# A change to a kernel

A Trainium2 kernel in raw Bass. Each change is traced through the code before it is run; then its result is given, and at the end why.

## The inputs

From the reference program:

~~~python
kernel_name = 'mk_gnn_ffn_d2_gnn_r32_5b02e3'
~~~

The reference program's inputs, by name, type and shape:

~~~text
x: float32 [96, 1024]
src: int32 [3072]
dst: int32 [3072]
edge_type_5: int32 [3072]
L0_gnn_edge_type_weights: float32 [4]
L0_gnn_wq: float32 [1024, 1024]
L0_gnn_bq: float32 [1024]
L0_gnn_wk: float32 [1024, 1024]
L0_gnn_bk: float32 [1024]
L0_gnn_wv: float32 [1024, 1024]
L0_gnn_bv: float32 [1024]
L0_gnn_wiq: float32 [1024, 1024]
L0_gnn_biq: float32 [1024]
L0_gnn_wik: float32 [1024, 1024]
L0_gnn_bik: float32 [1024]
L0_gnn_wiv: float32 [1024, 1024]
L0_gnn_biv: float32 [1024]
L0_gnn_wo: float32 [1024, 1024]
L0_gnn_bo: float32 [1024]
L0_ffn_centroid: float32 [8, 1024]
L0_ffn_Wg: float32 [8, 1024, 2736]
L0_ffn_bg: float32 [8, 2736]
L0_ffn_W1: float32 [8, 1024, 2736]
L0_ffn_b1: float32 [8, 2736]
L0_ffn_W2: float32 [8, 2736, 1024]
L0_ffn_b2: float32 [8, 1024]
L1_gnn_W: float32 [1024, 1024]
L1_gnn_b: float32 [1024]
L1_ffn_rhs: float32 [1024, 1024]
~~~

## The kernel

This version passes the check below. Parts that the changes do not touch are left out, as marked.

~~~python
import numpy as np
import concourse.bass as bass
from concourse import mybir
from contextlib import ExitStack
def gnn_moe_gcn_int8_kernel(nc, x_in, src_in, dst_in, etype_in, etw_in,
                            wq, bq, wk, bk, wv, bv, wiq, biq, wik, bik, wiv, biv, wo, bo,
                            centroid, Wg, bg, W1, b1, W2, b2, gcn_w, gcn_b, rhs_in, out):
    F32, BF16, I32 = mybir.dt.float32, mybir.dt.bfloat16, mybir.dt.int32
    ALU, ACT, AX = mybir.AluOpType, mybir.ActivationFunctionType, mybir.AxisListType
    P = 128
    N, D = x_in.shape
    KD = D // P
    HALF = D // 2
    HC = HALF // P
    NE, _, FF = Wg.shape
    FC = -(-FF // P)
    CW = [min(P, FF - P * c) for c in range(FC)]
    EDGES = src_in.shape[0]
    EC = EDGES // P
    DH = 64
    HEADS = D // DH
    NTYPES = etw_in.shape[0]
    LN_EPS, NEG, INT8_MAX = 1e-5, -1e30, 127.0
# ... lines 24 to 43 stand in the diff
    HSLOTS = 4
    WT2_SLOT, EARLY_SLOT = 4, 6
    LOAD_ORDER = [LQ, LIQ, LK, LIK, LV, LG, LIV, LO]
    SECOND = (LIQ, LIK, LIV, LO)
    LAST = {s: max(range(s, HALVES, HSLOTS)) for s in range(HSLOTS)}
    QUADRANT_OUT = (LQ, LK, LV)
    Q, B = 4, 32
    QF = D // Q
    TGROUPS = []
    def add_groups(name, n, first=0):
        for k in range(n):
            TGROUPS.append(((name, k), first if first == "a" else "va"[(first + k) % 2]))
    add_groups("x0", 2)
    add_groups("cols", 1, "a")
    add_groups("edges", 1, "a")
    for m in (LG, LO):
        for hf in range(2):
            add_groups(("w", m, hf), KD, "a")
    add_groups("probs", 4)
    add_groups("x1", 2)
    add_groups("we", 1)
    add_groups("q", 2)
    TINDEX = {name: i for i, (name, _) in enumerate(TGROUPS)}
    TB = 4
    def taken(i):
        who = TGROUPS[i][1]
        return who, sum(w == who for _, w in TGROUPS[:i + 1])
    VECTORS = [bq, biq, bk, bik, bv, biv]
    C_BG = len(VECTORS) * KD
    C_B1 = C_BG + NE * FC
    C_CEN = C_B1 + NE * FC
    NCOLS = C_CEN + KD * NE
    ctx = ExitStack()
    with ctx:
        def sb(name, shape, dt=F32):
# ... lines 79 to 84 stand in the diff
        x = sb("x", [N, D])
# ... lines 86 to 94 stand in the diff
        adjT = sb("adjT", [N, N])
        dinv = sb("dinv", [N, 1])
        ones = sb("ones", [P, P])
        stats = sb("stats", [N, 12])
        mv = sb("mv", [N, 4])
        dev = sb("dev", [N, 1])
        sc = sb("sc", [N, 8])
        at = {"arena": 0, "ring": 0}
        places = {"arena": arena[:, :], "ring": ring[:, EARLY_SLOT:SLOTS, :].rearrange("p s n -> p (s n)")}
        def carve(rows, n, dt=F32, place="arena"):
            words = n if dt != BF16 else -(-n // 2)
            v = places[place][0:rows, at[place]:at[place] + words]
            at[place] += words
            return v if dt == F32 else v.bitcast(dt)
        def chunked(v, n):
            return v.rearrange("p (k n) -> p k n", n=n)
# ... lines 111 to 114 left out
        b2_sb = carve(NE, D)
# ... lines 116 to 123 left out
        end = at["arena"]
        S = chunked(carve(N, HEADS * N, place="ring"), N)
# ... lines 126 to 144 left out
        junk = chunked(carve(P, 4 * P, BF16), P)
        dup = carve(P, EC)
        code = chunked(carve(P, 2 * EC), EC)
        etw = carve(N, NTYPES)
        spw = chunked(carve(N, 3 * NTYPES), NTYPES)
        mx = chunked(carve(N, 3 * HEADS), HEADS)
        dist = chunked(carve(N, 8 * NE), NE)
        cmp = carve(N, 3 * NE * NE).rearrange("p (a e f) -> p a e f", e=NE, f=NE)
        weT = carve(NE, N)
        csq = carve(NE, 2)
        at["arena"] = 0
        rhs_q = chunked(carve(P, KD * D, BF16), D)
        rblk = chunked(carve(P, KD * P), P)
        rscale = carve(P, D)
# ... lines 159 to 165 stand in the diff
        qf = ring[0:N, 4, 0:D]
        qb = ring[0:N, 4, D:D + D // 2].bitcast(BF16)
        qT = chunked(ring[:, 4, 2 * D:2 * D + KD * N // 2].bitcast(BF16), N)
# ... lines 169 to 175 stand in the diff
        s_edges = sem("s_edges")
        s_rows = sem("s_rows")
        s_small = sem("s_small")
        s_gcnb = sem("s_gcnb")
        s_rblk = sem("s_rblk")
        s_wt = sem("s_wt")
        s_full = [sem(f"s_full{s}") for s in range(SLOTS)]
        s_t = sem("s_t")
        s_tv = sem("s_tv")
        s_ta = sem("s_ta")
        s_o = sem("s_o")
        s_od = sem("s_od")
        s_s = sem("s_s")
        s_sd = sem("s_sd")
# ... lines 190 to 199 left out
        s_spe = sem("s_spe")
        s_spv = sem("s_spv")
        s_sub = sem("s_sub")
        s_exp = sem("s_exp")
        s_prob = sem("s_prob")
        s_adj = sem("s_adj")
        s_csq = sem("s_csq")
        s_xsq = sem("s_xsq")
        s_gd = sem("s_gd")
# ... lines 209 to 235 stand in the diff
        def half_loads(i):
            return Q if LOAD_ORDER[i // 2] <= LIV else 1
        def half_loaded(i):
            return 16 * sum(half_loads(j) for j in range(i % HSLOTS, i + 1, HSLOTS))
        def wait_taken(eng, name):
            who, n = taken(TINDEX[name])
            eng.wait_ge(s_tv if who == "v" else s_ta, n)
# ... lines 243 to 248 stand in the diff
        @block.sync
        def _(sp):
            def half_freed(i):
                m, hf = LOAD_ORDER[i // 2], i % 2
                if m <= LIV:
                    sp.wait_ge(s_wt, 2 * m + hf + 1)
                else:
                    sp.wait_ge(s_t, TINDEX[(("w", m, hf), KD - 1)] + 1)
            def small_loads():
                for k, (v, t) in enumerate(((src_in, 0), (dst_in, 1), (etype_in, 2))):
                    sp.dma_start(e_int[:, t, :], v.rearrange("(c j) -> c j", j=P)).then_inc(s_edges, 16)
                sp.wait_ge(s_rows0, 2)
                for i, v in enumerate(VECTORS):
                    rows = vec_rows[i * KD:(i + 1) * KD, :]
# ... lines 263 to 265 left out
                    else:
                        sp.dma_start(rows, v.rearrange("(k j) -> k j", j=P)).then_inc(s_rows, 16)
# ... lines 268 to 272 left out
                sp.dma_start(cen, centroid).then_inc(s_rows, 16)
                sp.dma_start(etw, etw_in.partition_broadcast(N)).then_inc(s_small, 16)
                sp.dma_start(b2_sb, b2).then_inc(s_small, 16)
                sp.dma_start(bo_row, bo.partition_broadcast(1)).then_inc(s_small, 16)
            sp.dma_start(x[:, :], x_in).then_inc(s_x, 16)
            for i in range(HALVES):
                m, hf, s = LOAD_ORDER[i // 2], i % 2, i % HSLOTS
                if i >= HSLOTS:
                    half_freed(i - HSLOTS)
                if i == 2:
                    small_loads()
                if m > LIV:
                    sp.dma_start(ring[:, s, :].rearrange("p (c i) -> p c i", i=D),
                                 SQUARES[m][hf * HALF:(hf + 1) * HALF, :].rearrange("(c p) i -> p c i", p=P)
                                 ).then_inc(s_full[s], 16)
                    continue
                w = SQUARES[m].rearrange("(o b) (q i) -> q b o i", b=B, q=Q)
                dst = ring[:, s, :].rearrange("p (o i) -> p o i", i=QF)
                for q in range(Q):
# ... lines 292 to 340 stand in the diff
            sp.wait_ge(s_out, 32)
        @block.gpsimd
        def _(pool):
            chain = [0]
            def link(ins):
                chain[0] += 1
                ins.then_inc(s_pool, 1)
                pool.wait_ge(s_pool, chain[0])
            nc.gpsimd.memset(bg_rows, 0.0).then_inc(s_rows0, 1)
            nc.gpsimd.memset(b1_rows, 0.0).then_inc(s_rows0, 1)
            link(nc.gpsimd.memset(ident[:, :], 0.0))
            link(nc.gpsimd.affine_select(out=ident[:, :], in_=ident[:, :], compare_op=ALU.not_equal, fill=1.0,
                                         base=0, pattern=[[-1, P]], channel_multiplier=1))
            link(nc.gpsimd.tensor_copy(ident_b[:, :], ident[:, :]))
# ... lines 355 to 373 left out
            for e in range(NE):
                blk_q = rhs_q.rearrange("p k (b n) -> p b k n", n=P)[:, e, :, :]
                pool.wait_ge(s_rmax, e + 1)
                nc.gpsimd.partition_all_reduce(rinv[:, 1, :], rmax, P, RMAX).then_inc(s_rall, 1)
                pool.wait_ge(s_rinv, e + 1)
                nc.gpsimd.tensor_tensor(rblk, rblk, rinv[:, 0:1, :].to_broadcast([P, KD, P]),
                                        ALU.mult).then_inc(s_rq, 1)
                pool.wait_ge(s_rq, 4 * e + 1)
                nc.gpsimd.tensor_scalar(rblk, rblk, INT8_MAX, -INT8_MAX, ALU.min, ALU.max).then_inc(s_rq, 1)
                pool.wait_ge(s_rq, 4 * e + 2)
                nc.gpsimd.tensor_scalar(rblk, rblk, ROUND, ROUND, ALU.add, ALU.subtract).then_inc(s_rq, 1)
                pool.wait_ge(s_rq, 4 * e + 3)
                nc.gpsimd.tensor_copy(blk_q, rblk).then_inc(s_rq, 1)
                pool.wait_ge(s_rq, 4 * e + 4)
        @block.scalar
        def _(act):
# ... lines 390 to 392 left out
            def take(name, dst, src):
                i = TINDEX[name]
                act.wait_ge(s_t, i + 1)
                nc.scalar.copy(dst, src).then_inc(s_ta, 1)
# ... lines 397 to 403 left out
            def take_product(m, hf):
                act.wait_ge(s_o, 2 * m + hf + 1)
                if m == LIV:
                    nc.scalar.copy(v2[:, hf * HALF:(hf + 1) * HALF], obank[hf][0:N, :]).then_inc(s_od, 1)
                    return
                dst = q2T if m == LIQ else k2T if m == LIK else linT
                for c in range(HC):
                    k = hf * HC + c
                    last = nc.scalar.activation(dst[:, k, :], obank[hf][:, c * N:(c + 1) * N], ACT.Identity,
                                                bias=cols[:, m * KD + k:m * KD + k + 1])
                last.then_inc(s_od, 1)
            take(("cols", 0), cols[:, :], tbank[2][:, 0:NCOLS])
            wait_taken(act, ("cols", 0))
            for m in range(LIV):
# ... lines 418 to 421 left out
                if m == 1:
# ... lines 423 to 425 left out
                    nc.scalar.activation(spw[:, 2, :], spw[:, 1, :], ACT.Ln, bias=1.0).then_inc(s_spe, 1)
            take_weights(LG, 0)
            take_weights(LG, 1)
            act.wait_ge(s_sd, S_ADJ + 1)
# ... lines 430 to 434 left out
            take_weights(LO, 0)
            take_weights(LO, 1)
            for j in range(4):
                name = ("probs", j)
                if taken(TINDEX[name])[0] == "a":
                    take(name, PT[:, 4 * j:4 * j + 4, :],
                         tbank[TINDEX[name] % TB][0:N, 0:4 * N].rearrange("p (h n) -> p h n", n=N))
            deviation(1)
            act.wait_ge(s_ln, 2)
            nc.scalar.activation(v2, ln, ACT.Square, accum_out=sc[:, 0:1]).then_inc(s_xsq, 1)
            name = ("x1", 1)
            take(name, aT[:, HC:KD, :], tbank[TINDEX[name] % TB][:, 0:HC * N].rearrange("p (k n) -> p k n", n=N))
            act.wait_ge(s_gd, 1)
# ... lines 448 to 464 stand in the diff
                           ).then_inc(s_z, 1)
            deviation(3)
            name = ("q", 1)
            take(name, qT[:, HC:KD, :], tbank[TINDEX[name] % TB][:, :].bitcast(BF16)[:, 0:HC * N]
                 .rearrange("p (k n) -> p k n", n=N))
        @block.vector
        def _(dve):
            chain = [0]
# ... lines 473 to 476 left out
            def norm(n, dst, quadrant_order=False):
# ... lines 478 to 480 left out
                nc.vector.tensor_scalar(mv[:, 2:3], mv[:, 1:2], LN_EPS, None, ALU.add).then_inc(s_var, 1)
# ... lines 482 to 492 left out
            def take(name, dst, src):
                dve.wait_ge(s_t, TINDEX[name] + 1)
                nc.vector.tensor_copy(dst, src).then_inc(s_tv, 1)
            def chunks(v, n=N):
                return v.rearrange("p (k n) -> p k n", n=n)
# ... lines 498 to 500 left out
            def later_same_edge(j):
                dve.wait_ge(s_s, S_KEY + j + 1)
                if j:
                    dve.wait_ge(s_sd, S_KEY + j)
# ... lines 505 to 508 left out
                last.then_inc(s_sd, 1)
            def last_edges(j):
                dve.wait_ge(s_s, S_CODE + j + 1)
                nc.vector.reduce_max(best[:, j, :], sbank[(S_CODE + j) % 2][0:N, 0:4 * N]
                                     .rearrange("p (c m) -> p m c", m=N), AX.X).then_inc(s_sd, 1)
            def adjacency():
                b = sbank[S_ADJ % 2]
                dve.wait_ge(s_s, S_ADJ + 1)
                link(nc.vector.tensor_tensor(adjT[:, :], b[0:N, 0:N], ident[0:N, 0:N], ALU.add))
                nc.vector.tensor_scalar(sc[:, 1:2], b[0:N, N:N + 1], 1.0, None, ALU.add).then_inc(s_sd, 1)
            def mask_values():
                dve.wait_ge(s_spe, 2)
                link(nc.vector.scalar_tensor_tensor(etw, etw, 0.0, spw[:, 2, :], ALU.max, ALU.add))
                dve.wait_ge(s_sd, S_CODE + 6)
# ... lines 523 to 533 left out
            def scores(r):
                for par in range(2):
                    j = S_SC + 2 * r + par
                    dve.wait_ge(s_s, j + 1)
                    nc.vector.scalar_tensor_tensor(
                        S[:, 8 * r + par:8 * r + 8:2, :], chunks(sbank[j % 2][0:N, 0:4 * N]), SCALE,
                        mask.rearrange("p (a m) -> p a m", a=1).to_broadcast([N, 4, N]),
                        ALU.mult, ALU.add).then_inc(s_sd, 1)
            def heads(v):
                return v.rearrange("p (h m) -> p h m", m=1).to_broadcast([N, HEADS, N])
            def softmax_a():
                dve.wait_ge(s_sd, S_SC + 4)
                link(nc.vector.reduce_max(mx[:, 0, :], S, AX.X))
                nc.vector.tensor_tensor(S, S, heads(mx[:, 0, :]), ALU.subtract).then_inc(s_sub, 1)
            def softmax_b():
# ... lines 549 to 551 left out
                nc.vector.tensor_tensor(S, S, heads(mx[:, 2, :]), ALU.mult).then_inc(s_prob, 1)
            def side_work(f):
# ... lines 554 to 556 left out
                if f == 2:
                    dve.wait_ge(s_sd, S_KEY + 6)
                    nc.vector.scalar_tensor_tensor(code[:, 1, :], dup, 0.0, code[:, 0, :], ALU.is_equal,
                                                   ALU.mult).then_inc(s_cval, 1)
                    dve.wait_ge(s_cval, 1)
                    dve.wait_ge(s_1h, 1)
                    nc.vector.tensor_tensor(dcode, dst1h, code[:, 1, :].rearrange("p (c n) -> p c n", n=1)
                                            .to_broadcast([P, EC, N]), ALU.mult).then_inc(s_dcode, 1)
# ... lines 565 to 575 left out
            def transpose_weights(i):
# ... lines 577 to 579 left out
                dve.wait_ge(s_full[s], half_loaded(i))
                if m >= 2:
                    dve.wait_ge(s_o, 2 * (m - 2) + 2)
                nb = HALF // B
                src = ring[:, s, :].rearrange("p (o k a) -> p k o a", k=KD, a=B)
                for k in range(KD):
                    row = weights(m)[:, k, :]
                    if m in QUADRANT_OUT:
                        dst = row.rearrange("p (j r b) -> p r j b", r=Q, b=B)[:, 2 * hf:2 * hf + 2]
                        last = nc.vector.transpose(dst, src[:, k].rearrange("p (r j) a -> p r j a", r=2))
                    else:
                        dst = row[:, hf * HALF:(hf + 1) * HALF].rearrange("p (o b) -> p o b", b=B)
                        last = nc.vector.transpose(dst, src[:, k])
                last.then_inc(s_wt, 1)
            def edge_rows():
                dve.wait_ge(s_edges, 48)
                link(nc.vector.tensor_copy(e_row[:, 0:3, :], e_int))
                nc.vector.scalar_tensor_tensor(e_row[:, 3, :], e_row[:, 0, :], float(N), e_row[:, 1, :],
                                               ALU.mult, ALU.add).then_inc(s_erow, 1)
# ... lines 599 to 628 left out
            for hf in range(2):
                j = S_PV + hf
                dve.wait_ge(s_s, j + 1)
                nc.vector.tensor_tensor(outT[:, hf * HC:(hf + 1) * HC, :], chunks(sbank[j % 2][:, 0:HC * N]),
                                        cols[:, LIV * KD + hf * HC:LIV * KD + (hf + 1) * HC]
                                        .rearrange("p (k n) -> p k n", n=1).to_broadcast([P, HC, N]),
                                        ALU.add).then_inc(s_sd, 1)
            for hf in range(2):
                xs = x[:, hf * HALF:(hf + 1) * HALF]
                dve.wait_ge(s_o, 2 * LO + hf + 1)
                nc.vector.tensor_tensor(xs, xs, obank[hf][0:N, :], ALU.add).then_inc(s_od, 1)
            dve.wait_ge(s_od, 2 * LO + 2)
# ... lines 641 to 643 left out
            dve.wait_ge(s_s, S_DIST + 1)
            dve.wait_ge(s_xsq, 1)
            nc.vector.tensor_scalar(dist[:, 4, :], sbank[S_DIST % 2][0:N, 0:NE], -2.0, sc[:, 0:1],
                                    ALU.mult, ALU.add).then_inc(s_sd, 1)
            dve.wait_ge(s_sd, S_DIST + 1)
# ... lines 649 to 651 left out
            nc.vector.tensor_scalar(dist[:, 2, :], dist[:, 1, :], sc[:, 2:3], None, ALU.subtract).then_inc(s_gd, 1)
# ... lines 653 to 657 left out
            link(nc.vector.tensor_tensor(cmp[:, 1, :, :], cmp[:, 0, :, :], cmp[:, 1, :, :], ALU.add))
            link(nc.vector.reduce_sum(dist[:, 5, :], cmp[:, 1, :, :], AX.X))
            dve.wait_ge(s_ga, 2)
            link(nc.vector.scalar_tensor_tensor(dist[:, 6, :], dist[:, 5, :], 2.0, dist[:, 3, :], ALU.is_lt,
                                                ALU.mult, accum_out=sc[:, 3:4]))
            link(nc.vector.reciprocal(sc[:, 4:5], sc[:, 3:4]))
            nc.vector.tensor_scalar(dist[:, 7, :], dist[:, 6, :], sc[:, 4:5], None, ALU.mult).then_inc(s_we, 1)
            take(("we", 0), weT, tbank[TINDEX[("we", 0)] % TB][0:NE, 0:N])
            for hf in range(2):
                j = S_WE + hf
                dve.wait_ge(s_s, j + 1)
                nc.vector.tensor_copy(we_b[:, hf * 4:hf * 4 + 4, :], chunks(sbank[j % 2][:, 0:4 * N])
                                      ).then_inc(s_sd, 1)
# ... lines 671 to 710 stand in the diff
            nc.vector.tensor_copy(zT[:, 0:HC, :], chunks(sbank[j % 2][:, 0:HC * N])).then_inc(s_sd, 1)
            dve.wait_ge(s_z, 1)
            dve.wait_ge(s_s, S_ROW + 1)
            nc.vector.tensor_copy(row_sum, sbank[S_ROW % 2][0:1, 0:N]).then_inc(s_sd, 1)
            for hf in range(2):
                xs = x[:, hf * HALF:(hf + 1) * HALF]
                dve.wait_ge(s_o, O_GCN + hf + 1)
                nc.vector.scalar_tensor_tensor(xs, obank[hf][0:N, :], dinv[:, :], xs, ALU.mult,
                                               ALU.add).then_inc(s_od, 1)
            dve.wait_ge(s_od, O_GCN + 2)
            norm(3, qf)
            dve.wait_ge(s_ln, 4)
            link(nc.vector.tensor_reduce(sc[:, 5:6], qf, AX.X, ALU.max, apply_absolute_value=True))
            link(nc.vector.tensor_scalar(sc[:, 6:7], sc[:, 5:6], 1e-12, 1.0 / INT8_MAX, ALU.max, ALU.mult))
# ... lines 725 to 727 left out
            nc.vector.tensor_scalar(qb, qf, ROUND, None, ALU.subtract).then_inc(s_q, 1)
            name = ("q", 0)
            take(name, qT[:, 0:HC, :], chunks(tbank[TINDEX[name] % TB][:, :].bitcast(BF16)[:, 0:HC * N]))
            for hf in range(2):
                cut = slice(hf * HALF, (hf + 1) * HALF)
                dve.wait_ge(s_o, O_INT8 + hf + 1)
                link(nc.vector.scalar_tensor_tensor(res[:, cut], obank[hf][0:N, :], sc[:, 6:7], rscale[0:N, cut],
                                                    ALU.mult, ALU.mult))
                nc.vector.tensor_tensor(res[:, cut], res[:, cut], x[:, cut], ALU.add).then_inc(s_res, 1)
        @block.tensor
        def _(pe):
# ... lines 739 to 744 left out
            def transpose_weights(m, hf):
                i = half_index(m, hf)
                s = i % HSLOTS
                pe.wait_ge(s_full[s], half_loaded(i))
# ... lines 749 to 762 left out
            def side(j):
                if j >= 2:
                    pe.wait_ge(s_sd, j - 1)
                return sbank[j % 2]
            def product(j):
                if j >= 2:
                    pe.wait_ge(s_od, j - 1)
                return obank[j % 2]
            def linear_T(m, hf, src):
# ... lines 772 to 778 left out
                last.then_inc(s_o, 1)
            def linear_rows(b, hf, w, src, bias_l=None, bias_r=None):
# ... lines 781 to 785 left out
                last.then_inc(s_o, 1)
# ... lines 787 to 801 left out
            def spread_keys(j):
# ... lines 803 to 806 left out
                last.then_inc(s_s, 1)
            def count_edges():
# ... lines 809 to 814 left out
                last.then_inc(s_s, 1)
            def spread_codes(j):
# ... lines 817 to 820 left out
                last.then_inc(s_s, 1)
            def scores(r):
                for par in range(2):
                    b = side(S_SC + 2 * r + par)
                    rows = slice(DH * par, DH * (par + 1))
# ... lines 826 to 828 left out
                    last.then_inc(s_s, 1)
            def side_work(f):
# ... lines 831 to 847 left out
                if f == 7:
                    pe.wait_ge(s_od, 2 * LIK + 2)
# ... lines 850 to 852 left out
            for m in range(LO):
# ... lines 854 to 858 left out
                else:
                    pe.wait_ge(s_od, 2 * m)
# ... lines 861 to 877 left out
            for hf in range(2):
# ... lines 879 to 882 left out
                last.then_inc(s_s, 1)
            pe.wait_ge(s_sd, S_PV + 2)
            for k in (KD - 2, KD - 1):
                wait_taken(pe, (("w", LO, 1), k))
# ... lines 887 to 891 left out
            wait_x_stage(pe, "x1")
            pe.wait_ge(s_csq, 1)
            b = side(S_DIST)
            for k in range(KD):
                nc.tensor.matmul(b[0:N, 0:NE], aT[:, k, :], cols[:, C_CEN + k * NE:C_CEN + (k + 1) * NE],
                                 start=(k == 0), stop=False)
            nc.tensor.matmul(b[0:N, 0:NE], spread(csq[:, 0:1], N), ident[0:NE, 0:NE], start=False, stop=True).then_inc(s_s, 1)
            pe.wait_ge(s_we, 1)
            b = open_bank(("we", 0))
            nc.tensor.transpose(b[0:NE, 0:N], dist[:, 7, :], ident[0:N, 0:N]).then_inc(s_t, 1)
            wait_taken(pe, ("we", 0))
            for hf in range(2):
                b = side(S_WE + hf)
# ... lines 905 to 965 stand in the diff
                for c in range(HC):
                    k = hf * HC + c
                    last = nc.tensor.matmul(b[:, c * N:(c + 1) * N], ln_t[:, k * P:(k + 1) * P], adjT[:, :],
                                            start=True, stop=True)
                last.then_inc(s_s, 1)
            nc.tensor.matmul(side(S_ROW)[0:1, 0:N], ones[0:N, 0:1], adjT[:, :], start=True, stop=True).then_inc(s_s, 1)
            pe.wait_ge(s_z, 1)
            pe.wait_ge(s_gcnb, 16)
            pe.wait_ge(s_sd, S_Z + 2)
            for hf in range(2):
                linear_rows(product(O_GCN + hf), hf, weights(LG), zT, row_sum, gcn_row[:, hf * HALF:(hf + 1) * HALF])
# ... lines 977 to 984 left out
            pe.wait_ge(s_rq, 4 * NE)
            for hf in range(2):
# ... lines 987 to 990 left out
                last.then_inc(s_o, 1)
# ... lines 992 to 1007 left out
    for i, (shape, dtype) in enumerate(_OUTS):
# ... lines 1009 to 1014 left out
~~~

## The check

Each version is built for the chip and then run in the instruction-level simulator with its race detector on. The run must end, and the outputs must be finite and agree with the reference within bounds. A version can fail by a data race, a semaphore race, a deadlock, NaN or inf, wrong values, a read of memory that it has not written, or a refusal by the build. The simulator fills memory that was never written with NaN and refuses most reads of bytes that still belong to an earlier tile.

## Change 1, to the kernel above

~~~diff
--- before.py
+++ after.py
@@ -24,20 +24,16 @@
     RMAX = bass.bass_isa.ReduceOp.max
     ROUND = 1.5 * 2.0 ** 23
     SCALE = 1.0 / float(np.sqrt(np.float32(DH)))
-    SLOTS, SLOT = 8, HC * D
+    SLOTS, SLOT, RAW = 8, HC * D, 3
+    UNIT, UNITS = SLOT // 2, 3
     GROUPS = [range(0, 4), range(4, 8), range(8, 12), range(12, 16), range(16, 19), range(19, 22)]
+    NG = len(GROUPS)
     GATE, UP, DOWN = range(3)
-    DEPTH = {GATE: 3, UP: 3, DOWN: 2}
-    def slot_of(g, kind):
-        return 3 * (g % DEPTH[kind]) + kind
     def group_width(g):
         return sum(CW[c] for c in GROUPS[g])
-    def parts(g, kind):
-        return 2 if kind == DOWN and group_width(g) % P else 1
-    def slot_parts(s):
-        return sum(parts(g, k) for g in range(len(GROUPS)) for k in range(3) if slot_of(g, k) == s)
-    def slot_parts_until(g, kind):
-        return sum(parts(h, kind) for h in range(g + 1) if slot_of(h, kind) == slot_of(g, kind))
+    LAST_STEP = NG * NE - 1
+    def first_unit(t):
+        return 0 if isinstance(t, int) and t == 0 else 6 * t - 2
     SQUARES = [wq, wiq, wk, wik, wv, wiv, wo, gcn_w]
     LQ, LIQ, LK, LIK, LV, LIV, LO, LG = range(8)
     HALVES = 2 * len(SQUARES)
@@ -79,6 +75,7 @@
             return ctx.enter_context(nc.sbuf_tensor(name, shape, dt))
         def sem(name):
             return ctx.enter_context(nc.semaphore(name))
+        ring_at = -(-nc.sbuf_base // 32) * 32
         ring = sb("ring", [P, SLOTS, SLOT])
         wt = sb("wt", [P, KD, D])
         arena = sb("arena", [P, 8032])
@@ -86,9 +83,6 @@
         aT = sb("aT", [P, KD, N])
         cols = sb("cols", [P, NCOLS])
         we_b = sb("we_b", [P, NE, N])
-        silu = sb("silu", [P, 2, N])
-        hid = sb("hid", [P, 2, N])
-        hT = sb("hT", [P, 2, N])
         ident = sb("ident", [P, P])
         ident_b = sb("ident_b", [P, P], BF16)
         ones_b = sb("ones_b", [P, 1], BF16)
@@ -159,7 +153,24 @@
         gcn_row = carve(1, D)
         rmax = carve(P, P)
         rinv = chunked(carve(P, 2 * P), P)
-        yT = chunked(ring[:, 0, 0:KD * N], N)
+        ex_at = [ring_at + RAW * SLOT * 4]
+        def expert_buffer(name, shape, dt):
+            v = nc.alloc_sbuf_tensor_at(name, [P] + shape, dt, offset=ex_at[0])
+            ex_at[0] += int(np.prod(shape)) * 4
+            assert ex_at[0] <= ring_at + SLOTS * SLOT * 4
+            return v
+        F32R = mybir.dt.float32r
+        w_hi = expert_buffer("w_hi", [UNITS, UNIT], F32R)
+        w_lo = expert_buffer("w_lo", [UNITS, UNIT], F32R)
+        x_hi = expert_buffer("x_hi", [KD, N], F32R)
+        x_lo = expert_buffer("x_lo", [KD, N], F32R)
+        h_hi = expert_buffer("h_hi", [HC, N], F32R)
+        h_lo = expert_buffer("h_lo", [HC, N], F32R)
+        gate_row = expert_buffer("gate_row", [HALF], F32)
+        up_row = expert_buffer("up_row", [HALF], F32)
+        silu = expert_buffer("silu", [HC, N], F32)
+        hid = expert_buffer("hid", [HC, N], F32)
+        h_full = expert_buffer("h_full", [HC, N], F32)
         ln_t = ring[0:N, 1, 0:D]
         zT = chunked(ring[:, 2, 0:KD * N], N)
         row_sum = ring[0:1, 3, 0:N]
@@ -169,7 +180,8 @@
         res = ring[0:N, 5, 0:D]
         bank = [ctx.enter_context(nc.psum_tensor(f"bank{i}", [P, HALF], F32)) for i in range(8)]
         tbank, obank, sbank = bank[0:4], bank[4:6], bank[6:8]
-        gate_bank, up_bank, acc_bank = tbank[0:2], tbank[2:4], obank
+        gate_bank, up_bank, gateT_bank, upT_bank = tbank
+        acc_bank = obank
         s_const = sem("s_const")
         s_rows0 = sem("s_rows0")
         s_x = sem("s_x")
@@ -209,27 +221,30 @@
         s_ga = sem("s_ga")
         s_we = sem("s_we")
         s_init = sem("s_init")
-        s_gate = sem("s_gate")
-        s_up = sem("s_up")
-        s_gfree = sem("s_gfree")
-        s_ufree = sem("s_ufree")
+        s_split_x = sem("s_split_x")
+        s_hi = sem("s_hi")
+        s_lo = sem("s_lo")
+        s_unit = sem("s_unit")
+        s_rowsT = sem("s_rowsT")
+        s_tr = sem("s_tr")
+        s_silu = sem("s_silu")
         s_hid = sem("s_hid")
-        s_h = sem("s_h")
-        s_hfree = sem("s_hfree")
+        s_hf = sem("s_hf")
+        s_hh = sem("s_hh")
+        s_hl = sem("s_hl")
+        s_acc = sem("s_acc")
         s_rmax = sem("s_rmax")
         s_rall = sem("s_rall")
         s_rscale = sem("s_rscale")
         s_rinv = sem("s_rinv")
         s_rq = sem("s_rq")
-        s_y = sem("s_y")
         s_z = sem("s_z")
         s_q = sem("s_q")
         s_res = sem("s_res")
         s_out = sem("s_out")
         block = ctx.enter_context(nc.Block())
-        S_KEY, S_ADJ, S_CODE, S_SC, S_PV, S_DIST, S_WE, S_Y, S_Z, S_ROW = 0, 6, 7, 13, 17, 19, 20, 22, 24, 26
+        S_KEY, S_ADJ, S_CODE, S_SC, S_PV, S_DIST, S_WE, S_Z, S_ROW = 0, 6, 7, 13, 17, 19, 20, 22, 24
         O_GCN, O_INT8 = 2 * LG, 2 * LG + 2
-        CHUNKS = NE * FC
         ROW_LOADS = 16 * (len(VECTORS) + 5)
         def half_index(m, hf):
             return 2 * LOAD_ORDER.index(m) + hf
@@ -243,6 +258,46 @@
         def early_tenants_gone(eng):
             eng.wait_ge(s_sd, S_WE + 2)
             eng.wait_ge(s_init, 1)
+        RAW_HALVES = {s: half_loaded(LAST[s]) // 16 for s in range(RAW)}
+        def raw_slot(t, kind):
+            if isinstance(t, int):
+                n = kind if t == 0 else 2 + 3 * (t - 1) + kind
+                return (n if t <= LAST_STEP else 3 * t - 1) % RAW
+            return (2 + kind) % RAW
+        def raw_loads(e, s, kind):
+            t = NG * e + s
+            if isinstance(t, int) and t == 0:
+                n = 1
+            elif isinstance(t, int) and t > LAST_STEP:
+                n = LAST_STEP + 2
+            elif kind == GATE:
+                n = t
+            elif kind == UP:
+                n = t + 1
+            else:
+                n = (NG + 1) * e + s + 1 + s // NG
+            slot = raw_slot(t, kind)
+            return 16 * (n + RAW_HALVES[slot])
+        def unit_views(t, j, g):
+            if isinstance(t, int) and t == 0:
+                u = j
+            elif isinstance(t, int) and t > LAST_STEP:
+                u = first_unit(t) + j - 4
+            else:
+                u = 1 + j
+            kind, h = j // 2, j % 2
+            if isinstance(t, int) and t > LAST_STEP:
+                slot = raw_slot(t, GATE)
+            else:
+                slot = raw_slot(t, kind)
+            if kind == DOWN:
+                n, w = (2, 2)[h] if len(GROUPS[g]) - 2 * h >= 2 else 1, D
+            else:
+                n, w = KD // 2, group_width(g)
+            at = h * (2 * D if kind == DOWN else n * w)
+            cut = lambda v: v.rearrange("p (k w) -> p k w", w=w)
+            u %= UNITS
+            return cut(ring[:, slot, at:at + n * w]), cut(w_hi[:, u, 0:n * w]), cut(w_lo[:, u, 0:n * w])
         def wait_x_stage(eng, n):
             wait_taken(eng, (n, 0))
             wait_taken(eng, (n, 1))
@@ -292,49 +347,52 @@
                     nb = HALF // B
                     sp.dma_start(dst[B * q:B * (q + 1), :, :], w[q, :, hf * nb:(hf + 1) * nb, :]
                                  ).then_inc(s_full[s], 16)
-            def load_group(e, g):
+            def load_up_like(e, g, slot, src):
                 c0, w = GROUPS[g][0] * P, group_width(g)
-                for kind, src in ((GATE, Wg), (UP, W1)):
-                    s = slot_of(g, kind)
-                    release(e, g, kind)
-                    sp.dma_start(ring[:, s, 0:KD * w].rearrange("p (k w) -> p k w", w=w),
-                                 src[e, :, c0:c0 + w].rearrange("(k p) w -> p k w", p=P)).then_inc(s_full[s], 16)
-                s = slot_of(g, DOWN)
-                release(e, g, DOWN)
-                whole = w // P
-                dst = ring[:, s, :].rearrange("p (c d) -> p c d", d=D)
-                sp.dma_start(dst[:, 0:whole, :], W2[e, c0:c0 + whole * P, :].rearrange("(c p) d -> p c d", p=P)
-                             ).then_inc(s_full[s], 16)
+                sp.dma_start(ring[:, slot, 0:KD * w].rearrange("p (k w) -> p k w", w=w),
+                             src[e, :, c0:c0 + w].rearrange("(k p) w -> p k w", p=P)).then_inc(s_full[slot], 16)
+            def load_down(e, g, slot):
+                w = group_width(g)
+                whole, row = w // P, e * FF + GROUPS[g][0] * P
+                rows = W2.rearrange("e f d -> (e f) d")
+                dst = ring[:, slot, :].rearrange("p (c d) -> p c d", d=D)
+                sp.dma_start(dst[:, 0:whole, :], rows[bass.ds(row, whole * P), :].rearrange("(c p) d -> p c d", p=P)
+                             ).then_inc(s_full[slot], 16)
                 if w % P:
-                    sp.dma_start(dst[0:w % P, whole, :], W2[e, c0 + whole * P:c0 + w, :]).then_inc(s_full[s], 16)
-            def release(e, g, kind):
-                s = slot_of(g, kind)
-                if isinstance(e, int) and g < DEPTH[kind]:
-                    if s < HSLOTS:
-                        half_freed(LAST[s])
-                    elif s < EARLY_SLOT:
-                        sp.wait_ge(s_o, 2 * LO + 2)
-                    else:
-                        early_tenants_gone(sp)
-                else:
-                    d = DEPTH[kind]
-                    before = GROUPS[g - d][-1] + 1 - (FC if g < d else 0)
-                    done = {GATE: s_gate, UP: s_up, DOWN: s_hfree}[kind]
-                    sp.wait_ge(done, e * FC + before + (2 if kind == DOWN else 0))
+                    sp.dma_start(dst[0:w % P, whole, :], rows[bass.ds(row + whole * P, w % P), :]).then_inc(s_full[slot], 16)
             def load_block(e):
-                if not isinstance(e, int):
+                if not isinstance(e, int) or e > 0:
                     sp.wait_ge(s_rq, 4 * e)
                 sp.dma_start(rblk, rhs_in.rearrange("(k p) (b n) -> b p k n", p=P, n=P)[e]).then_inc(s_rblk, 16)
-            for g in range(len(GROUPS)):
-                load_group(0, g)
-                if g == 2:
-                    sp.dma_start(gcn_row, gcn_b.partition_broadcast(1)).then_inc(s_gcnb, 16)
-                    load_block(0)
-            with sp.Fori(1, NE) as e:
-                for g in range(len(GROUPS)):
-                    load_group(e, g)
-                    if g == 2:
-                        load_block(e)
+            def raw_free(n):
+                sp.wait_ge(s_lo, 2 * n - 2 * RAW + 2)
+            def load_step(e, s):
+                t = NG * e + s
+                n = 3 * t - 1
+                raw_free(n + UP)
+                load_up_like(e, s % NG, raw_slot(t, UP), W1[s // NG:NE])
+                raw_free(n + DOWN)
+                load_down(e, s - 1, raw_slot(t, DOWN))
+                if not isinstance(t, int) or t < LAST_STEP:
+                    raw_free(n + 3)
+                    load_up_like(e, (s + 1) % NG, raw_slot(t + 1, GATE), Wg[(s + 1) // NG:NE])
+                if s == 2:
+                    load_block(e)
+            half_freed(LAST[0])
+            load_up_like(0, 0, 0, Wg)
+            half_freed(LAST[1])
+            load_up_like(0, 0, 1, W1)
+            half_freed(LAST[2])
+            load_up_like(0, 1, 2, Wg)
+            early_tenants_gone(sp)
+            sp.dma_start(gcn_row, gcn_b.partition_broadcast(1)).then_inc(s_gcnb, 16)
+            with sp.Fori(0, NE - 1) as e:
+                for s_ in range(1, NG + 1):
+                    load_step(e, s_)
+            for s_ in range(1, NG):
+                load_step(NE - 1, s_)
+            raw_free(3 * (LAST_STEP + 1) - 1)
+            load_down(NE - 1, NG - 1, raw_slot(LAST_STEP + 1, GATE))
             for hf in range(2):
                 sp.wait_ge(s_res, hf + 1)
                 sp.dma_start(out[:, hf * HALF:(hf + 1) * HALF], res[:, hf * HALF:(hf + 1) * HALF]).then_inc(s_out, 16)
@@ -448,17 +506,63 @@
             nc.scalar.activation(dist[:, 1, :], dist[:, 0, :], ACT.Sqrt).then_inc(s_ga, 1)
             act.wait_ge(s_gd, 2)
             nc.scalar.activation(dist[:, 3, :], dist[:, 2, :], ACT.Exp).then_inc(s_ga, 1)
-            act.sem_inc(s_gfree, 2)
-            with act.Fori(0, NE) as e:
-                for c in range(FC):
+            name = ("x1", 0)
+            wait_x_stage(act, "x1")
+            nc.scalar.copy(x_hi[:, :, :], aT[:, :, :]).then_inc(s_split_x, 1)
+            def split(t, j, g, loaded=None):
+                if loaded is not None:
+                    act.wait_ge(s_full[loaded[0]], loaded[1])
+                u = first_unit(t) + j if not (isinstance(t, int) and t > LAST_STEP) else first_unit(t) + j - 4
+                if not isinstance(u, int) or u >= UNITS:
+                    act.wait_ge(s_unit, u - UNITS + 1)
+                raw, hi, _ = unit_views(t, j, g)
+                nc.scalar.copy(hi, raw).then_inc(s_hi, 1)
+            def step_units(e, s, kind, g):
+                t = NG * e + s
+                split(t, 2 * kind, g, (raw_slot(t, kind), raw_loads(e, s, kind)))
+                split(t, 2 * kind + 1, g)
+            def take_row(t, kind, g):
+                first = first_unit(t)
+                act.wait_ge(s_unit, first + 2 * kind + 2)
+                dst, src = ((gate_row, gate_bank), (up_row, up_bank))[kind]
+                w = group_width(g)
+                nc.scalar.copy(dst[0:N, 0:w], src[0:N, 0:w]).then_inc(s_rowsT, 1)
+            def silu_step(e, g):
+                act.wait_ge(s_tr, NG * e + g + 1)
+                for i, c in enumerate(GROUPS[g]):
                     w = CW[c]
-                    act.wait_ge(s_gate, e * FC + c + 1)
-                    act.wait_ge(s_ufree, e * FC + c + 1)
-                    nc.scalar.activation(silu[0:w, c % 2, :], gate_bank[c % 2][0:w, 0:N], ACT.Silu,
-                                         bias=cols[0:w, bass.ds(e * FC + (C_BG + c), 1)]).then_inc(s_gfree, 1)
-            act.wait_ge(s_hfree, CHUNKS + 2)
-            nc.scalar.copy(yT[:, HC:KD, :], acc_bank[1][:, 0:HC * N].rearrange("p (k n) -> p k n", n=N)
-                           ).then_inc(s_y, 1)
+                    last = nc.scalar.activation(silu[0:w, i, :], gateT_bank[0:w, i * N:(i + 1) * N], ACT.Silu,
+                                                bias=cols[0:w, bass.ds(e * FC + (C_BG + c), 1)])
+                last.then_inc(s_silu, 1)
+            def h_high(e, g):
+                act.wait_ge(s_hf, NG * e + g + 1)
+                n = len(GROUPS[g])
+                nc.scalar.copy(h_hi[:, 0:n, :], h_full[:, 0:n, :]).then_inc(s_hh, 1)
+            def act_step(e, s):
+                t, g = NG * e + s, s % NG
+                step_units(e, s, GATE, g)
+                silu_step(e, s - 1)
+                step_units(e, s, UP, g)
+                h_high(e, s - 1)
+                split(t, 4, s - 1, (raw_slot(t, DOWN), raw_loads(e, s, DOWN)))
+                take_row(t, GATE, g)
+                split(t, 5, s - 1)
+                take_row(t, UP, g)
+            act.wait_ge(s_o, 2 * LO + 2)
+            step_units(0, 0, GATE, 0)
+            step_units(0, 0, UP, 0)
+            take_row(0, GATE, 0)
+            take_row(0, UP, 0)
+            with act.Fori(0, NE - 1) as e:
+                for s_ in range(1, NG + 1):
+                    act_step(e, s_)
+            for s_ in range(1, NG):
+                act_step(NE - 1, s_)
+            t = LAST_STEP + 1
+            split(t, 4, NG - 1, (raw_slot(t, GATE), raw_loads(NE, 0, GATE)))
+            split(t, 5, NG - 1)
+            silu_step(NE - 1, NG - 1)
+            h_high(NE - 1, NG - 1)
             deviation(2)
             act.wait_ge(s_s, S_Z + 2)
             nc.scalar.copy(zT[:, HC:KD, :], sbank[(S_Z + 1) % 2][:, 0:HC * N].rearrange("p (k n) -> p k n", n=N)
@@ -671,40 +775,73 @@
             dve.wait_ge(s_adj, 1)
             link(nc.vector.reciprocal(dinv[:, :], sc[:, 5:6]))
             link(nc.vector.tensor_scalar(adjT[:, :], adjT[:, :], dinv[:, :], None, ALU.mult))
-            dve.sem_inc(s_ufree, 2)
-            with dve.Fori(0, NE) as e:
-                blk = rblk.rearrange("p k n -> p n k")
-                we_e = we_b[:, e, :]
-                for c in range(FC):
+            dve.wait_ge(s_split_x, 1)
+            nc.vector.tensor_tensor(x_lo[:, :, :], aT[:, :, :], x_hi[:, :, :].bitcast(F32), ALU.subtract
+                                    ).then_inc(s_split_x, 1)
+            def split(t, j, g):
+                u = first_unit(t) + j if not (isinstance(t, int) and t > LAST_STEP) else first_unit(t) + j - 4
+                dve.wait_ge(s_hi, u + 1)
+                raw, hi, lo = unit_views(t, j, g)
+                nc.vector.tensor_tensor(lo, raw, hi.bitcast(F32), ALU.subtract).then_inc(s_lo, 1)
+            def gated(e, g):
+                t = NG * e + g
+                dve.wait_ge(s_silu, t + 1)
+                for i, c in enumerate(GROUPS[g]):
                     w = CW[c]
-                    dve.wait_ge(s_up, e * FC + c + 1)
-                    dve.wait_ge(s_gfree, e * FC + c + 3)
-                    nc.vector.scalar_tensor_tensor(hid[0:w, c % 2, :], up_bank[c % 2][0:w, 0:N],
-                                                   cols[0:w, bass.ds(e * FC + (C_B1 + c), 1)], silu[0:w, c % 2, :],
-                                                   ALU.add, ALU.mult).then_inc(s_ufree, 1)
-                    dve.wait_ge(s_ufree, e * FC + c + 3)
-                    dve.wait_ge(s_hfree, e * FC + c + 1)
-                    nc.vector.tensor_tensor(hT[0:w, c % 2, :], hid[0:w, c % 2, :], we_e[0:w, :],
-                                            ALU.mult).then_inc(s_h, 1)
-                    if c == FC // 2:
-                        dve.wait_ge(s_rblk, 16 * e + 16)
-                        nc.vector.tensor_reduce(rmax, blk, AX.X, ALU.max, apply_absolute_value=True
-                                                ).then_inc(s_rmax, 1)
-                    if c == 16:
-                        dve.wait_ge(s_rall, e + 1)
-                        nc.vector.tensor_scalar(rmax, rinv[:, 1, :], 1e-12, 1.0 / INT8_MAX,
-                                                ALU.max, ALU.mult).then_inc(s_rscale, 1)
-                        dve.wait_ge(s_rscale, e + 1)
-                        nc.vector.reciprocal(rinv[:, 0, :], rmax).then_inc(s_rinv, 1)
-                        nc.vector.tensor_copy(rscale[:, bass.ts(e, P)], rmax)
-            dve.wait_ge(s_hfree, CHUNKS + 2)
-            nc.vector.tensor_copy(yT[:, 0:HC, :], chunks(acc_bank[0][:, 0:HC * N])).then_inc(s_y, 1)
+                    last = nc.vector.scalar_tensor_tensor(hid[0:w, i, :], upT_bank[0:w, i * N:(i + 1) * N],
+                                                          cols[0:w, bass.ds(e * FC + (C_B1 + c), 1)],
+                                                          silu[0:w, i, :], ALU.add, ALU.mult)
+                last.then_inc(s_hid, 1)
+                dve.wait_ge(s_hid, t + 1)
+                n = len(GROUPS[g])
+                nc.vector.tensor_tensor(h_full[:, 0:n, :], hid[:, 0:n, :],
+                                        we_b[:, bass.ds(e, 1), :].to_broadcast([P, n, N]), ALU.mult).then_inc(s_hf, 1)
+            def h_low(e, g):
+                dve.wait_ge(s_hh, NG * e + g + 1)
+                n = len(GROUPS[g])
+                nc.vector.tensor_tensor(h_lo[:, 0:n, :], h_full[:, 0:n, :], h_hi[:, 0:n, :].bitcast(F32),
+                                        ALU.subtract).then_inc(s_hl, 1)
+            def rhs_maxima(e):
+                dve.wait_ge(s_rblk, 16 * e + 16)
+                nc.vector.tensor_reduce(rmax, rblk.rearrange("p k n -> p n k"), AX.X, ALU.max,
+                                        apply_absolute_value=True).then_inc(s_rmax, 1)
+            def rhs_scales(e):
+                dve.wait_ge(s_rall, e + 1)
+                nc.vector.tensor_scalar(rmax, rinv[:, 1, :], 1e-12, 1.0 / INT8_MAX,
+                                        ALU.max, ALU.mult).then_inc(s_rscale, 1)
+                dve.wait_ge(s_rscale, e + 1)
+                nc.vector.reciprocal(rinv[:, 0, :], rmax).then_inc(s_rinv, 1)
+                nc.vector.tensor_copy(rscale[:, bass.ts(e, P)], rmax)
+            def dve_step(e, s):
+                t, g = NG * e + s, s % NG
+                split(t, 0, g)
+                split(t, 1, g)
+                gated(e, s - 1)
+                split(t, 2, g)
+                split(t, 3, g)
+                h_low(e, s - 1)
+                split(t, 4, s - 1)
+                if s == 4:
+                    rhs_maxima(e)
+                if s == 5:
+                    rhs_scales(e)
+                split(t, 5, s - 1)
+            for j in range(4):
+                split(0, j, 0)
+            with dve.Fori(0, NE - 1) as e:
+                for s_ in range(1, NG + 1):
+                    dve_step(e, s_)
+            for s_ in range(1, NG):
+                dve_step(NE - 1, s_)
+            split(LAST_STEP + 1, 4, NG - 1)
+            split(LAST_STEP + 1, 5, NG - 1)
+            gated(NE - 1, NG - 1)
+            h_low(NE - 1, NG - 1)
             for hf in range(2):
                 xs = x[:, hf * HALF:(hf + 1) * HALF]
-                j = S_Y + hf
-                dve.wait_ge(s_s, j + 1)
-                nc.vector.tensor_tensor(xs, xs, sbank[j % 2][0:N, :], ALU.add).then_inc(s_sd, 1)
-            dve.wait_ge(s_sd, S_Y + 2)
+                dve.wait_ge(s_unit, 6 * LAST_STEP + 6)
+                nc.vector.tensor_tensor(xs, xs, acc_bank[hf][0:N, :], ALU.add).then_inc(s_acc, 1)
+            dve.wait_ge(s_acc, 2)
             norm(2, ln_t)
             j = S_Z
             dve.wait_ge(s_s, j + 1)
@@ -905,61 +1042,69 @@
                 for i in range(4):
                     last = nc.tensor.matmul(b[:, i * N:(i + 1) * N], spread(ident[0:NE, 4 * hf + i:4 * hf + i + 1], P), weT, start=True, stop=True)
                 last.then_inc(s_s, 1)
-            for hf in range(2):
-                pe.wait_ge(s_od, O_GCN)
-                b = acc_bank[hf]
-                for c in range(HC):
-                    k = hf * HC + c
-                    last = nc.tensor.matmul(b[:, c * N:(c + 1) * N], b2_sb[:, k * P:(k + 1) * P], weT,
-                                            start=(c == 0), stop=False, skip_group_check=True)
+            pe.wait_ge(s_od, O_GCN)
+            for hf in range(2):
+                last = nc.tensor.matmul(acc_bank[hf][0:N, :], weT, b2_sb[:, hf * HALF:(hf + 1) * HALF],
+                                        start=True, stop=False)
             last.then_inc(s_init, 1)
             for i in range(TINDEX[("q", 0)] - TB, TINDEX[("q", 0)]):
                 wait_taken(pe, TGROUPS[i][0])
-            def slot_view(g, kind):
-                return ring[:, slot_of(g, kind), :]
-            def wait_loaded(e, g, kind):
-                s = slot_of(g, kind)
-                pe.wait_ge(s_full[s], e * (16 * slot_parts(s)) + (half_loaded(LAST[s]) if s < HSLOTS else 0)
-                           + 16 * slot_parts_until(g, kind))
-            group_of = {c: g for g, cs in enumerate(GROUPS) for c in cs}
-            def expand(e, c):
-                g, w = group_of[c], CW[c]
-                off = (c - GROUPS[g][0]) * P
-                gw = group_width(g)
-                for kind, b, s_done, s_free in ((GATE, gate_bank[c % 2], s_gate, s_gfree),
-                                                (UP, up_bank[c % 2], s_up, s_ufree)):
-                    if c == GROUPS[g][0]:
-                        wait_loaded(e, g, kind)
-                    pe.wait_ge(s_free, e * FC + c + 1)
-                    W = slot_view(g, kind)[:, 0:KD * gw].rearrange("p (k w) -> p k w", w=gw)
-                    for k in range(KD):
-                        last = nc.tensor.matmul(b[0:w, 0:N], W[:, k, off:off + w], aT[:, k, :],
-                                                start=(k == 0), stop=(k == KD - 1))
-                    last.then_inc(s_done, 1)
-            def contract(e, c):
-                g, w = group_of[c], CW[c]
-                if c == GROUPS[g][0]:
-                    wait_loaded(e, g, DOWN)
-                pe.wait_ge(s_h, e * FC + c + 1)
-                W = slot_view(g, DOWN).rearrange("p (c d) -> p c d", d=D)[0:w, c - GROUPS[g][0], :]
-                for k in range(KD):
-                    last = nc.tensor.matmul(acc_bank[k // HC][:, (k % HC) * N:(k % HC + 1) * N],
-                                            W[:, k * P:(k + 1) * P], hT[0:w, c % 2, :],
-                                            start=False, stop=False, skip_group_check=True)
-                last.then_inc(s_hfree, 1)
-            pe.sem_inc(s_hfree, 2)
-            with pe.Fori(0, NE) as e:
-                for c in range(FC):
-                    expand(e, c)
-                    if c >= 1:
-                        contract(e, c - 1)
-                contract(e, FC - 1)
-            pe.wait_ge(s_y, 2)
-            for hf in range(2):
-                b = side(S_Y + hf)
-                for c in range(HC):
-                    last = nc.tensor.transpose(b[0:N, c * P:(c + 1) * P], yT[:, hf * HC + c, :], ident[:, :])
-                last.then_inc(s_s, 1)
+            def multiply(b, x_parts, w_parts, start, stop):
+                for i, (xp, wp) in enumerate(((0, 0), (1, 0), (0, 1))):
+                    last = nc.tensor.matmul(b, x_parts[xp], w_parts[wp], start=(start and i == 0),
+                                            stop=(stop and i == 2))
+                return last
+            def wide(t, kind, g, first):
+                b = (gate_bank, up_bank)[kind]
+                w = group_width(g)
+                for h in range(2):
+                    pe.wait_ge(s_lo, first + 2 * kind + h + 1)
+                    _, hi, lo = unit_views(t, 2 * kind + h, g)
+                    for i in range(KD // 2):
+                        k = h * (KD // 2) + i
+                        last = multiply(b[0:N, 0:w], (x_hi[:, k, :], x_lo[:, k, :]), (hi[:, i, :], lo[:, i, :]),
+                                        k == 0, k == KD - 1)
+                    last.then_inc(s_unit, 1)
+            def down(t, h, g, u, end=False):
+                pe.wait_ge(s_lo, u + 1)
+                _, hi, lo = unit_views(t, 4 + h, g)
+                chunks_ = list(GROUPS[g])[2 * h:2 * h + 2]
+                for i, c in enumerate(chunks_):
+                    rows = slice(0, CW[c])
+                    for hf in range(2):
+                        cut = slice(hf * HALF, (hf + 1) * HALF)
+                        last = multiply(acc_bank[hf][0:N, :], (h_hi[rows, 2 * h + i, :], h_lo[rows, 2 * h + i, :]),
+                                        (hi[rows, i, cut], lo[rows, i, cut]), False, end and i == len(chunks_) - 1)
+                last.then_inc(s_unit, 1)
+            def to_columns(t, g):
+                pe.wait_ge(s_rowsT, 2 * t + 2)
+                for row, b in ((gate_row, gateT_bank), (up_row, upT_bank)):
+                    for i, c in enumerate(GROUPS[g]):
+                        last = nc.tensor.transpose(b[0:CW[c], i * N:(i + 1) * N], row[0:N, i * P:i * P + CW[c]],
+                                                   ident[0:N, 0:N])
+                last.then_inc(s_tr, 1)
+            def pe_step(e, s):
+                t, g = NG * e + s, s % NG
+                first = first_unit(t)
+                wide(t, GATE, g, first)
+                wide(t, UP, g, first)
+                pe.wait_ge(s_hl, t)
+                down(t, 0, s - 1, first + 4)
+                to_columns(t, g)
+                down(t, 1, s - 1, first + 5)
+            pe.wait_ge(s_split_x, 2)
+            wide(0, GATE, 0, 0)
+            wide(0, UP, 0, 0)
+            to_columns(0, 0)
+            with pe.Fori(0, NE - 1) as e:
+                for s_ in range(1, NG + 1):
+                    pe_step(e, s_)
+            for s_ in range(1, NG):
+                pe_step(NE - 1, s_)
+            t = LAST_STEP + 1
+            pe.wait_ge(s_hl, t)
+            down(t, 0, NG - 1, first_unit(t))
+            down(t, 1, NG - 1, first_unit(t) + 1, end=True)
             pe.wait_ge(s_ln, 3)
             for hf in range(2):
                 b = side(S_Z + hf)
~~~

### Trace

1. Hunks in order.
   - Constants: `RAW = 3`, `UNIT`, `UNITS = 3`, `first_unit`; slot helpers removed.
   - `ring_at`; the `silu`, `hid`, `hT` tensors removed.
   - `expert_buffer` lays `w_hi`…`h_full` over ring slots 3 to 7.
   - Banks: `gateT_bank` and `upT_bank` take tbank[2:4]; `acc_bank = obank`.
   - Semaphores replaced; S_Y removed, so S_Z = 22 and S_ROW = 24.
   - `raw_slot`, `raw_loads`, `unit_views` added.
   - SP loads three raw slots; `gcn_row` and `rblk` loads moved.
   - Act: hi copies, row takes, silu, `h_high`.
   - DVE: lo subtractions, `gated`, `h_low`, rhs scales, residual add from `acc_bank`.
   - PE: row-oriented products, transposes, `down`.

2. Space. With KD = 8, D = 1024 and 22 chunks, SLOT is 4096 words (16384 B). Slots 3..7 give 81920 B. `w_hi` + `w_lo` take 49152 B, the two rows 4096 B, and x, h, silu, hid and h_full take 144·N B. N = 96 gives 67072 B in all. It fits, and the assert agrees.

3. Tenants beneath the buffers. `w_hi` covers slot 3 and half of 4; `w_lo` ends where slot 6 starts. Slot 3's last half is LO's, and slots 4 and 5 are the second weight buffer. Act issues `act.wait_ge(s_o, 2 * LO + 2)` before any split, and DVE's lo writes follow through `s_hi`. `x_hi` in slot 6 is written after `wait_x_stage(act, "x1")` and `s_gd` 2, when softmax, PV and LO are past. Some early carves are left out, so only the printed ones are closed.

4. Load counts. For t ≥ 1, `raw_slot` gives GATE 2, UP 0, DOWN 1. Slot 1 has one load at t = 0, then one per DOWN, two when s = 6. At e=0, s=6 that is 8, and the formula gives 6+1+1 = 8. At e=1, s=1 it is 9, and the formula gives 7+1+1 = 9. The final DOWN goes to slot 143 % 3 = 2: 47 gate loads plus two parts make 49 = LAST_STEP + 2. The counts hold.

5. Raw reuse. Load n feeds units 2n and 2n+1. `raw_free(n)` waits `s_lo` ≥ 2(n−3)+2, which is both lo units of load n−3, and each lo waited for its hi. At n = 3 it is 2; at n = 143 it is 282. The ragged W2 part leaves rows of the third chunk stale, but the earlier halves wrote them. They are finite, and `rows = slice(0, CW[c])` keeps them out of the product.

6. Could the loop deadlock? At a middle step with first = f, Act GATE splits wait `s_unit` f−2 and f−1, the UP splits f and f+1, and the DOWN splits f+2 and f+3. PE produces those before it needs the lo being made: the unit behind f−1 is the previous `down` half 0, whose `s_hl` is already posted. `gated` needs silu, issued before Act's UP splits; `h_low` needs `h_high`, issued after them. No cycle is seen.

7. Banks. `wide(t+1)` overwrites the gate and up banks; `to_columns(t)` waited `s_rowsT` ≥ 2t+2, both reads. `to_columns(t)` overwrites the T banks after `s_hl` ≥ t, which follows silu and gated of t−1. `acc_bank` opens with start=True over [N,512], and every later product has start False. DVE reads it at `s_unit` ≥ 6·47+6 = 288, the total number of units. GCN products come after `s_ln` 3, behind `s_acc` 2. `side(24)` waits `s_sd` 23, posted by DVE's zT copy.

8. h buffers, regular steps. `h_high` in Act step t+1 rewrites `h_hi`, which PE's `down(t, ·)` reads. Before it, Act's second UP split has u = first(t+1)+3 and waits `s_unit` ≥ first(t+1)+1. That unit is behind both halves of `down` in step t. `h_low` follows through `s_hh`. Ordered for t+1 up to 47.

9. h buffers, the tail. Is the same order present where there is no UP split? After step 47 Act runs `split(t, 4, ...)`, `split(t, 5, ...)`, `silu_step`, `h_high`, with t = 48. Here first_unit(48) = 286, so u = 286 and 287. The waits are `s_unit` ≥ 284 and ≥ 285. A value of 285 means units 0..284 are complete. Step 47 starts at unit 280, so `down(47, 0)` is unit 284 and `down(47, 1)` is unit 285. The second half is not covered; 286 would be needed.

10. Other paths that might order unit 285.
    - `silu_step(7, 5)` waits `s_tr` ≥ 48, posted by `to_columns(47)`. In `pe_step` the order is `down(t, 0, ...)`, `to_columns(t, g)`, `down(t, 1, ...)`, so this precedes unit 285.
    - `h_high` waits `s_hf` 48, from DVE's `gated`. That waits `s_silu` 48, and before it `s_hi` 288, both from Act.
    - The final `load_down` waits `s_lo` 282.
    - `take_row(47, UP)` waits `s_unit` 284.
    None implies that unit 285 is complete.

11. Same bytes? `down(47, 1, 4)` uses group 4 (chunks 16..18). `[2:4]` gives one chunk, reading `h_hi[rows, 2, :]` and `h_lo[rows, 2, :]` in six matmuls. `h_high(7, 5)` writes `h_hi[:, 0:3, :]`, as group 5 has three chunks, index 2 included. `h_low(7, 5)` writes `h_lo[:, 0:3, :]` after `s_hh`, with no PE wait either. Act and DVE therefore write bytes that PE may be reading. The Trainium skill's architecture page says engines run in parallel and are ordered only by semaphores. The silu, gated, h_full chain usually gives PE time, but nothing requires it.

12. Remaining places. The weight units in the tail, 286 and 287, reuse buffers of 283 and 284, which the waits cover. `hid[:, 0:n, :]` at group 5 reads rows above the ragged width, written by earlier groups. `rmax`, `rinv` and `rblk` reuse passes through `s_rall` and `s_rq` 4e. The float32r operands are whole tensors written in that dtype, and their subtraction uses an F32 bitcast; the Trainium skill does not give their rounding, so accuracy stays a smaller doubt.

13. Weighing. Space, counts, banks and the main loop close. The tail lacks the order that the UP splits give elsewhere: Act's `h_hi` write against PE's unit 285, and DVE's `h_lo` write likewise. A detector that follows semaphores should report it; one that judges only by timing might miss it. The forecast is a data race near the end of the expert phase.

Verdict before the run: it fails with a data race (chance of passing: 30 in 100).

### Result

The version failed with a data race.

~~~text
RaceCondition: Single-core race (core 0)
WRITE(h_hi_53) without proper synchronization with prior op READ(h_hi_53) which is PE instruction #4385, but this WRITE is only synchronized with PE instructions through #4379.
Prior Instruction I-4204 :  PE Matmult out=[dt.float32@bank5_set:[[512, 96], [1, 512]]] in=[dt.float32r@w_lo_50_set+512:[[6144, 128], [1, 512]], dt.float32r@h_hi_53_set+192:[[384, 128], [1, 96]]] start_tensor_calc=False stop_tensor_calc=False tile_size=(128, 128) tile_position=(0, 0)  update:S[s_unit]++1
Current Instruction I-1368 : ACT TensorCopy wait:S[s_hf]>=48 out=[dt.float32r@h_hi_53_set:[[384, 128], [1, 288]]] in=[dt.float32@h_full_59_set:[[384, 128], [1, 288]]]  update:S[s_hh]++1
~~~

## Trying a fix

Steps 9 to 11 found this fault. The unordered READ of `h_hi` at +192 is row 2 times 96 in `down(47, 1)`, unit 285, and `PE instruction #4385` is six past `#4379`, that unit's six matmuls. The WRITE waiting `s_hf` >= 48 is `h_high(7, 5)`.

~~~diff
--- before.py
+++ after.py
@@ -563,4 +563,5 @@
             split(t, 5, NG - 1)
             silu_step(NE - 1, NG - 1)
+            act.wait_ge(s_unit, first_unit(t))
             h_high(NE - 1, NG - 1)
             deviation(2)
~~~

Here `first_unit(t)` is 286, which counts unit 285 as done before Act rewrites `h_hi`; DVE's `h_lo` write follows through `s_hh`. PE posts that count before its wait for `s_hl` 48, and needs only `s_lo` 286 for it, so no cycle arises. The patch takes no space. What remains is a race in left-out lines, or the accuracy of the split products, that the first failure hid. Chance of passing: 80 in 100.

The patched version passed the check.

The pass confirms that the missing wait was the fault. The added line cures it, since `h_high` must follow unit 285. It gives up the overlap of that last copy with `down(47, 1)`. "needs only `s_lo` 286 for it" is false: before that count PE also waits for `s_hl` 47 and `s_rowsT` 96, both posted without `h_high(7, 5)`, so no cycle arises. The patched version was not run on a chip.

## Why change 1 failed

The deciding rule is from the Trainium skill's architecture page: engines run in parallel, only semaphores order them, and unsynchronised access to the same memory is a real hazard. Before the change, `dve.wait_ge(s_hfree, e * FC + c + 1)` held each write of `hT` for its last reader. A chip is exposed to the race, though the silu, `hid` and `h_full` chain likely gives PE enough time in most runs (not run).

The trace in hindsight. The forecast was right, and steps 9 to 11 decided it. The `h_lo` write that step 11 names as a second instance was not reported; the patched version orders it through `s_hh`. The passing run also settles, for the simulator, the doubt about float32r accuracy in step 12 and the absence of a deadlock argued in step 6. Step 3 rests partly on left-out early carves, as it says. Step 13's doubt whether the detector would report the pair is settled: it did.

To carry over. When a software-pipelined loop gets a hand-written tail, list the waits that each buffer rewrite inherited from neighbouring work in a regular step, here the UP splits before `h_high`, and recount whether the tail's remaining waits still cover the last reader.
